# A change to a kernel

A Trainium2 kernel in raw Bass. Each change is traced through the code before it is run; then its result is given, and at the end why.

## The inputs

From the reference program:

~~~python
kernel_name = 'mk_seq_preln_d2_jaxref_r8_4417a1'
~~~

The reference program's inputs, by name, type and shape:

~~~text
L0_attn_x: float32 [2, 1024, 128]
L0_attn_ln1_g: float32 [2, 128]
L0_attn_ln1_b: float32 [2, 128]
L0_attn_ln2_g: float32 [2, 128]
L0_attn_ln2_b: float32 [2, 128]
L0_attn_wq: float32 [2, 128, 128]
L0_attn_bq: float32 [2, 128]
L0_attn_wk: float32 [2, 128, 128]
L0_attn_bk: float32 [2, 128]
L0_attn_wv: float32 [2, 128, 128]
L0_attn_bv: float32 [2, 128]
L0_attn_wo: float32 [2, 128, 128]
L0_attn_w1: float32 [2, 128, 512]
L0_attn_b1: float32 [2, 512]
L0_attn_w2: float32 [2, 512, 128]
L0_ffn_wqkv: float32 [2, 128, 1536]
L0_ffn_q_scale: float32 [2, 64]
L0_ffn_k_scale: float32 [2, 64]
L0_ffn_wo: float32 [2, 512, 128]
L0_ffn_ln_g: float32 [2, 128]
L0_ffn_ln_b: float32 [2, 128]
L0_ffn_w1: float32 [2, 128, 682]
L0_ffn_b1: float32 [2, 682]
L0_ffn_w2: float32 [2, 341, 128]
L0_ffn_b2: float32 [2, 128]
L1_attn_qkv_w: float32 [128, 384]
L1_attn_qkv_b: float32 [384]
L1_attn_rq_w: float32 [128, 32]
L1_attn_rq_b: float32 [32]
L1_attn_rkv_w: float32 [128, 64]
L1_attn_rkv_b: float32 [64]
L1_attn_rout_w: float32 [32, 128]
L1_attn_rout_b: float32 [128]
L1_attn_out_w: float32 [128, 128]
L1_attn_out_b: float32 [128]
L1_attn_gl_w: float32 [8, 1]
L1_attn_gr_w: float32 [8, 1]
L1_ffn_Wr: float32 [128, 64]
L1_ffn_br: float32 [64]
L1_ffn_Wup: float32 [64, 128, 32]
L1_ffn_bup: float32 [64, 32]
L1_ffn_Wgate: float32 [64, 128, 32]
L1_ffn_bgate: float32 [64, 32]
L1_ffn_Wdown: float32 [64, 32, 128]
L1_ffn_bdown: float32 [64, 128]
~~~

## The kernel

This version passes the check below. Parts that the changes do not touch are left out, as marked.

~~~python
from contextlib import ExitStack
import numpy as np
import concourse.bass as bass
from concourse import mybir
P = 128
T = 2048
SEQ = 1024
NB = T // SEQ
NT = T // P
TPS = SEQ // P
CH = 512
NCH = T // CH
LAYERS = 2
# ... lines 14 to 19 left out
E = 64
EH = 32
GROUP = 64
NGRP = T // GROUP
BUDGET = NGRP * 16
EBLK = E * EH // P
# ... lines 26 to 31 left out
ds = bass.ds
def build(nc, a, out):
    ctx = ExitStack()
    with ctx, nc.allow_non_contiguous_dma(reason="biases as columns, one element per partition"):
        def sb(name, shape, dt=F32, stack=ctx):
            return stack.enter_context(nc.sbuf_tensor(name, shape, dt))
        groups = {}
        def sems(phase, names, stack=ctx):
            if (phase, stack) not in groups:
                groups[phase, stack] = [stack.enter_context(nc.semaphore(f"{phase}_{n}")) for n in names.split()]
            return groups[phase, stack]
# ... lines 43 to 49 left out
        def chain(eng, sem, base=0):
# ... lines 51 to 57 left out
        X = sb("X", [P, T])
        H = sb("H", [P, T])
        XL = sb("XL", [P, T])
# ... lines 61 to 68 left out
        loaded, turned, kept, made = sems("start", "loaded turned kept made")
        with ExitStack() as st:
            xtok = sb("xtok", [P, NT, P], stack=st)
            with nc.Block() as block:
                @block.sync
                def _(sp):
                    sp.dma_start(ident[:], a["c_ident"]).then_inc(loaded, 16)
                    sp.dma_start(xtok[:], a["L0_attn_x"].rearrange("b (n p) d -> p (b n) d", p=P)).then_inc(loaded, 16)
                @block.vector
                def _(dve):
# ... lines 79 to 84 left out
                    dve.wait_ge(loaded, 32)
                    dve.tensor_copy(identb[:], ident[:]).then_inc(made, 1)
                    for c in range(NCH):
                        dve.wait_ge(turned, c + 1)
                        dve.tensor_copy(X[:, cs(c)], bank[c]).then_inc(kept, 1)
                @block.tensor
                def _(pe):
                    pe.wait_ge(loaded, 32)
# ... lines 93 to 97 left out
        def layer_norm(tag, src, dst, gain=None, bias=None, loads=None, shift=False, add=None):
            g = loaded, moved, mean_rdy, centred, squared, var_rdy, std_rdy, inv, spread, scaled, normed = sems(
# ... lines 100 to 102 left out
            with ExitStack() as st:
# ... lines 104 to 110 left out
                with nc.Block() as block:
                    if loads is not None:
                        @block.sync
                        def _(sp):
                            total[0] = loads(sp, loaded)
                            sp.wait_ge(loaded, total[0])
                    @block.vector
                    def _(dve):
# ... lines 119 to 128 left out
                        if gain is not None and loads is not None:
                            dve.wait_ge(loaded, total[0])
# ... lines 131 to 140 left out
                    def _(act):
                        if shift:
                            for c in range(NCH):
                                o = c * CH + (1 if c * CH % SEQ == 0 else 0)
                                act.activation(hs[HALF:P, o:(c + 1) * CH], src[HALF:P, o - 1:(c + 1) * CH - 1], ACT.Copy).then_inc(moved, 1)
# ... lines 146 to 174 left out
        def project_add(tag, weights, sources, dst):
            g = summed, added = sems("project", "summed added")
            with nc.Block() as block:
# ... lines 178 to 184 left out
                def _(dve):
                    for c in range(NCH):
                        dve.wait_ge(summed, c + 1)
                        dve.tensor_tensor(dst[:, cs(c)], dst[:, cs(c)], bank[c], ALU.add).then_inc(added, 1)
            clear(g)
        def attention(tag, kind, units, heads, width, scale, Q, K, V, q_heads, mask, result, bias):
            g = (ready, copied, staged, scored, maxed, shifted, exped, turned, kept, mixed, summed, inverted, normed,
                 back, stored, valued, out_kept, out_turned) = sems(
# ... lines 193 to 201 left out
            with ExitStack() as st:
# ... lines 203 to 243 left out
                with nc.Block() as block:
                    @block.gpsimd
                    def _(pool):
                        pool.memset(qt[:] if kind == "heads" else qz[:], 0.0).then_inc(ready, 1)
                        n0 = 1
                        if kind == "band":
                            pool.memset(pr[:], 0.0).then_inc(ready, 1)
                            n0 += 1
                        if kind == "heads":
                            pool.memset(vz[:], 0.0).then_inc(ready, 1)
                            pool.wait_ge(ready, 2)
                            pool.memset(vz[:, :, :, :].rearrange("p k o (h w) -> p (k o) h w", h=per)[:, :, :, VW // 2:VW // 2 + width], 1.0).then_inc(ready, 1)
                            n0 += 2
                        pool.wait_ge(ready, n0)
                        def tile(n, first):
                            if kind == "heads":
                                pool.wait_ge(copied, n + 1)
                            for k in range(units):
                                if not first:
                                    pool.wait_ge(scored, (n - 1) * units + k + 1)
                                if kind == "full":
                                    last = pool.tensor_copy(qz[64 * k:64 * k + 64, k, 0, :], Q[64 * k:64 * k + 64, ds(n * P, P)])
                                elif kind == "band":
                                    v = qz[:, k, :, :].rearrange("p (b o) n -> p b o n", o=2)
                                    pool.tensor_copy(v[0:64, :, 0, :], Q[0:64, 2 * k:2 * k + 2, ds(n * P, P)]).then_inc(staged, 1)
                                    last = pool.tensor_copy(v[64:128, :, 1, :], Q[64:128, 2 * k:2 * k + 2, ds(n * P, P)])
                                else:
                                    last = pool.tensor_tensor(
                                        qz[:, k, :, :], qt[:, k, :].unsqueeze(1).broadcast_to([P, per, P]),
                                        q_heads.unsqueeze(2).broadcast_to([P, per, P]), ALU.mult)
                                last.then_inc(staged, 1)
                                if kind == "heads":
                                    if not first:
                                        pool.wait_ge(mixed, (n - 1) * units + k + 1)
                                    pool.tensor_copy(vz[:, k, :, :].rearrange("p o (h w) -> p o h w", h=per)[:, :, :, 0:width],
                                                     V[:, ds(n * P, 2 * P)].rearrange("p (o h d) -> p o h d", o=2, d=width)[:, :, k * per:(k + 1) * per, :]).then_inc(valued, 1)
# ... lines 280 to 284 left out
                    def _(pe):
# ... lines 286 to 360 left out
                        run(pe, lambda: pe.wait_ge(ready, 1), scores, turn, behind)
# ... lines 362 to 366 left out
                    def _(dve):
                        def shift(n, k, U, early):
# ... lines 369 to 382 left out
                            if kind == "band":
                                dve.tensor_tensor(sh[:, b, :, :].rearrange("p (a h) n -> p a h n", h=2), sview(b),
                                                  m.unsqueeze(3).broadcast_to([P, 2, 2, keys]), ALU.subtract).then_inc(shifted, 1)
# ... lines 386 to 394 left out
                        def norm(n):
# ... lines 396 to 412 left out
                            dve.tensor_tensor(osb[:, :].rearrange("p (h w) -> p h w", w=width), o[:, :, 0:width],
                                              su[:].unsqueeze(2).broadcast_to([P, heads, width]), ALU.mult).then_inc(normed, 1)
# ... lines 415 to 421 left out
                    def _(act):
                        def keep(n, k, U, first):
# ... lines 424 to 433 left out
                            act.activation(pt[:, k % 2, :], psb[:, 4:6, :].rearrange("p a n -> p (a n)"), ACT.Copy).then_inc(kept, 1)
# ... lines 435 to 445 left out
                        def keep_out(n):
                            act.wait_ge(mixed, (n + 1) * units)
                            act.activation(ot[:], psb[:, 6, 0:units * VW], ACT.Copy).then_inc(out_kept, 1)
                        def store(n):
                            act.wait_ge(back, n + 1)
                            if turns > 1:
                                act.activation(result[:, :, ds(n * P, P)], bank[7].rearrange("p (j n) -> p j n", n=P), ACT.Copy).then_inc(stored, 1)
                            else:
                                act.activation(result[:, ds(n * P, P)], psb[:, 7, 0:P], ACT.Identity, bias=bias).then_inc(stored, 1)
                        def begin():
                            if kind == "band":
                                act.wait_ge(ready, 2)
                            elif kind == "heads":
                                act.wait_ge(ready, 1)
                        def fetch(n):
                            act.activation(qt[:], Q[:, :, ds(n * P, P)], ACT.Copy).then_inc(copied, 1)
                        def tile(n, first, last):
                            U = n * units
                            for k in range(units):
                                if kind == "heads" and k == 0 and not last:
                                    act.wait_ge(staged, (n + 1) * units)
                                    fetch(n + 1)
                                keep(n, k, U + k, first)
                                if k + 2 < units:
                                    exp(n, k + 2, U + k + 2, False)
                                elif not last:
                                    exp(n + 1, k + 2 - units, U + k + 2, False)
# ... lines 473 to 488 left out
        with ExitStack() as st:
# ... lines 490 to 496 left out
            with nc.Fori(0, LAYERS) as l:
                def row(name, l=l):
                    return a[name][ds(l, 1), :]
                def loads(sp, sem, l=l):
                    parts = [(rot[:], a["c_rot"])]
# ... lines 502 to 507 left out
                    for d, s in parts:
                        sp.dma_start(d, s).then_inc(sem, 16)
                    return 16 * len(parts)
                layer_norm("n1", H, XL, g1[:, 0:1], b1n[:, 0:1], loads)
                with ExitStack() as sa:
# ... lines 513 to 517 left out
                    g = qk_rdy, qk_out, v_rdy, v_out = sems("A1", "qk_rdy qk_out v_rdy v_out", st)
                    with nc.Block() as block:
                        @block.tensor
                        def _(pe):
                            for c in range(NCH):
                                for i, w in enumerate((wq, wk)):
# ... lines 524 to 526 left out
                                    pe.matmul(bank[n % 4], w[:], XL[:, cs(c)], start=True, stop=True).then_inc(qk_rdy, 1)
# ... lines 528 to 542 left out
                        def _(act):
                            for c in range(NCH):
                                act.wait_ge(v_rdy, c + 1)
                                act.activation(V3[:, c * 8:(c + 1) * 8, 0:DH], bank[4 + c].rearrange("p (g w) -> p g w", w=DH),
                                               ACT.Copy).then_inc(v_out, 1)
# ... lines 548 to 551 left out
                g = hid_rdy, scaled, sig_rdy, hid_out, sum_rdy, added = sems("A4", "hid_rdy scaled sig_rdy hid_out sum_rdy added", st)
                with ExitStack() as sa, nc.Block() as block:
# ... lines 554 to 556 left out
                    def _(pe):
# ... lines 558 to 562 left out
                        for u in range(4 * NCH):
# ... lines 564 to 566 left out
                            pe.matmul(bank[u % 4], w1[:, j * P:(j + 1) * P], XL[:, cs(c)], start=True, stop=True).then_inc(hid_rdy, 1)
# ... lines 568 to 580 left out
                    def _(dve):
                        dve.tensor_scalar(bhs[:], bh[:], 1.702, None, ALU.mult).then_inc(scaled, 1)
                        def add(c):
                            dve.wait_ge(sum_rdy, 4 * c + 4)
                            dve.tensor_tensor(H[:, cs(c)], H[:, cs(c)], bank[4 + c], ALU.add).then_inc(added, 1)
# ... lines 586 to 597 left out
        with ExitStack() as st:
# ... lines 599 to 616 left out
            def ffn_weights(l):
                parts = [(w1[:], a["L0_ffn_w1"][ds(l, 1)].rearrange("a p n -> (a p) n")),
# ... lines 619 to 627 left out
            def issue(sp, sem, parts):
                for d, s in parts:
                    sp.dma_start(d, s).then_inc(sem, 16)
                return 16 * len(parts)
            layer_norm("n3", X, H, add=H, loads=lambda sp, sem: issue(
                sp, sem, [(raw[:], a["c_xpos"].rearrange("p (q s n) -> p q s n", q=2, s=2)), (mraw[:], a["c_band"])] + attention_weights(0)))
            with nc.Fori(0, LAYERS) as l:
                with ExitStack() as sa:
# ... lines 636 to 639 left out
                    g = (loaded, moved, zeroed, staged, made, squared, v_kept, summed, rooted, inv, roped, unit, turned, q_kept, k_kept,
                         dstep, scaled) = sems("F1", "loaded moved zeroed staged made squared v_kept summed rooted inv roped unit "
                                               "turned q_kept k_kept dstep scaled", st)
                    with ExitStack() as sc, nc.Block() as block:
# ... lines 644 to 653 left out
                        def _(sp, l=l):
                            sp.wait_ge(loaded, issue(sp, loaded, ffn_weights(l)))
                        @block.gpsimd
                        def _(pool):
                            pool.memset(KT[:, :, 0:P], 0.0)
                            pool.memset(V3[:, 0:1, :, :], 0.0).then_inc(zeroed, 1)
                            def finish(n, o, first):
                                pool.wait_ge(roped, n + 1)
                                pool.tensor_tensor(rs[:, o, :], rs[:, o, :], rc[:, o, :], ALU.add).then_inc(unit, 1)
                                pool.wait_ge(unit, 2 * n + 1)
# ... lines 664 to 666 left out
                                pool.tensor_tensor(ru[:, o, :].rearrange("p (h d) -> p h d", d=DH), rs[:, o, :].rearrange("p (h d) -> p h d", d=DH),
                                                   rn[:, o, :].unsqueeze(2).broadcast_to([P, 2 * HEADS, DH]), ALU.mult).then_inc(unit, 1)
# ... lines 669 to 674 left out
                        def _(pe):
# ... lines 676 to 685 left out
                            def turn(n, o, first):
                                pe.wait_ge(unit, 2 * n + 2)
# ... lines 688 to 705 left out
                        def _(dve):
# ... lines 707 to 718 left out
                            def rope(n, o, first):
                                dve.wait_ge(squared, n + 1)
                                if not first:
                                    dve.wait_ge(unit, 2 * n - 2)
# ... lines 723 to 742 left out
                        def _(act):
                            v = H[HALF:P, :].rearrange("p (b n) -> p b n", b=NB)
                            w = hs[HALF:P, :].rearrange("p (b n) -> p b n", b=NB)
                            act.activation(w[:, :, 1:SEQ], v[:, :, 0:SEQ - 1], ACT.Copy).then_inc(moved, 1)
                            def stage(n, o):
                                act.activation(hst[:, o, :], hs[:, ds(n * P, P)], ACT.Copy).then_inc(staged, 1)
                            def tile(n, o, first, last):
                                act.wait_ge(made, n + 1)
                                if not first:
                                    act.wait_ge(summed, n - 1)
                                act.activation(sq[:, o, :], psb[:, 2 * o:2 * o + 2, :].rearrange("p a n -> p (a n)"), ACT.Square).then_inc(squared, 1)
                                act.activation(V[:, ds((n + 1) * HD, HD)], bank[4], ACT.Copy).then_inc(v_kept, 1)
                                if not last:
                                    stage(n + 2, o)
                                act.wait_ge(summed, n + 1)
                                act.activation(rn[:, o, :], rn[:, o, :], ACT.Sqrt).then_inc(rooted, 1)
                            def keep(n):
                                act.wait_ge(turned, n + 1)
                                act.activation(QT[:, :, ds(n * P, P)], bank[5].rearrange("p (j n) -> p j n", n=P), ACT.Copy).then_inc(q_kept, 1)
                                act.activation(KT[:, :, ds(P + n * P, P)], bank[6].rearrange("p (j n) -> p j n", n=P), ACT.Copy).then_inc(k_kept, 1)
# ... lines 763 to 783 left out
                layer_norm("n4", H, XL, lg[:, 0:1], lb[:, 0:1], shift=True,
                           loads=lambda sp, sem, l=l: issue(sp, sem, attention_weights((l + 1) % LAYERS)))
                g = a_rdy, g_rdy, gelu_rdy, hid_out, sum_rdy, added = sems("F4", "a_rdy g_rdy gelu_rdy hid_out sum_rdy added", st)
                with ExitStack() as sa, nc.Block() as block:
# ... lines 788 to 792 left out
                    def _(pe):
# ... lines 794 to 798 left out
                        for u in range(NU):
# ... lines 800 to 803 left out
                            pe.matmul(psb[0:m, 2 * (u % 2), :], w1[:, FFN_HID + o:FFN_HID + o + m], XL[:, cs(c)], start=True, stop=True).then_inc(g_rdy, 1)
                            pe.matmul(psb[0:m, 2 * (u % 2) + 1, :], w1[:, o:o + m], XL[:, cs(c)], start=True, stop=True).then_inc(a_rdy, 1)
# ... lines 806 to 818 left out
                    def _(dve):
                        def add(c):
                            dve.wait_ge(sum_rdy, NJ * c + NJ)
                            dve.scalar_tensor_tensor(out=H[:, cs(c)], in0=bank[4 + c], scalar=bo[:, 0:1], in1=H[:, cs(c)],
                                                     op0=ALU.add, op1=ALU.add).then_inc(added, 1)
# ... lines 824 to 839 left out
        with ExitStack() as st:
# ... lines 841 to 858 left out
            def loads(sp, sem):
                parts = [(wqkv[:], a["L1_attn_qkv_w"]), (wrq[:], a["L1_attn_rq_w"]), (wrkv[:], a["L1_attn_rkv_w"]),
# ... lines 861 to 869 left out
                for d, s in parts:
                    sp.dma_start(d, s).then_inc(sem, 16)
                return 16 * len(parts)
            layer_norm("n5", X, XL, loads=loads, add=H)
            with ExitStack() as sa:
# ... lines 875 to 879 left out
                g = loaded, picked, qk_rdy, qk_out, upper, rest, q_rdy, k_rdy, q_kept, k_kept, v_rdy, v_out, rq_rdy, rq_out, zeroed = sems(
                    "G1", "loaded picked qk_rdy qk_out upper rest q_rdy k_rdy q_kept k_kept v_rdy v_out rq_rdy rq_out zeroed", st)
                with ExitStack() as sc, nc.Block() as block:
# ... lines 883 to 888 left out
                    def _(sp):
                        sp.dma_start(mraw[:], a["c_local"]).then_inc(loaded, 16)
                    @block.tensor
                    def _(pe):
                        def project(c):
                            for i in range(2):
# ... lines 895 to 897 left out
                                pe.matmul(bank[i], wqkv[:, i * P:(i + 1) * P], XL[:, cs(c)], start=True, stop=True).then_inc(qk_rdy, 1)
                            if c:
                                pe.wait_ge(rq_out, c)
                            pe.matmul(psb[0:LD, 2, :], wrq[:], XL[:, cs(c)], start=True, stop=True).then_inc(rq_rdy, 1)
                            if c:
                                pe.wait_ge(v_out, c)
                            for j in range(4):
                                last = pe.matmul(psb[:, 3, j * P:(j + 1) * P], XL[:, (4 * c + j) * P:(4 * c + j + 1) * P],
# ... lines 906 to 919 left out
                        pe.wait_ge(picked, 1)
# ... lines 921 to 925 left out
                    def _(dve):
# ... lines 927 to 946 left out
                        dve.wait_ge(loaded, 16)
# ... lines 948 to 959 left out
                    def _(act):
                        act.activation(repr_[:, :, :].rearrange("p a n -> p (a n)"), rep[:], ACT.Copy).then_inc(picked, 1)
                        def keep(c):
                            for u in range(NU):
                                n = NU * c + u
                                act.wait_ge(q_rdy, n + 1)
                                act.activation(QX[:, u, cs(c)], bank[4 + n % 2], ACT.Copy).then_inc(q_kept, 1)
                        for c in range(NCH):
                            for i in range(2):
# ... lines 969 to 973 left out
                                act.activation(hi[:, c % 2, i, :], qk[:, c % 2, i, :], ACT.Copy).then_inc(upper, 1)
                            act.wait_ge(v_rdy, c + 1)
                            act.activation(V[:, P + c * CH:P + (c + 1) * CH], bank[3], ACT.Copy).then_inc(v_out, 1)
# ... lines 977 to 981 left out
            g = (loaded, dstep, pooled, proj, keyed, valued, scored, shifted, exped, turned, kept, mixed, normed, back) = sems(
                "G3", "loaded dstep pooled proj keyed valued scored shifted exped turned kept mixed normed back", st)
            with ExitStack() as sa, nc.Block() as block:
# ... lines 985 to 998 left out
                def _(sp):
                    sp.dma_start(mraw[:], a["c_latent"]).then_inc(loaded, 16)
                @block.vector
                def _(dve):
                    step = chain(dve, dstep)
                    y = XL[:, :].rearrange("p (b l o) -> p b l o", b=NB, o=POOL)
# ... lines 1005 to 1008 left out
                    dve.wait_ge(loaded, 16)
# ... lines 1010 to 1012 left out
                    dve.tensor_tensor(rkz[:, :, :, :], rk[:, :].rearrange("p (b l) -> p b l", b=NB).unsqueeze(2).broadcast_to([LD, NB, LH, LAT]),
                                      hm[0:LD, 0:LH].unsqueeze(1).unsqueeze(3).broadcast_to([LD, NB, LH, LAT]), ALU.mult).then_inc(keyed, 1)
# ... lines 1015 to 1018 left out
                    for b in range(NB):
                        dve.wait_ge(scored, b + 1)
                        step(dve.tensor_reduce(mx[:], sview, AX, ALU.max))
                        dve.tensor_tensor(sh[:, :, :, :].rearrange("p t h n -> p (t h) n"), sview,
                                          mx[:].unsqueeze(2).broadcast_to([P, TPS * LH, LAT]), ALU.subtract).then_inc(shifted, 1)
# ... lines 1024 to 1030 left out
                        dve.tensor_tensor(on[:, :, :].rearrange("p t (h d) -> p (t h) d", d=DH),
                                          psb[:, 6, 0:TPS * LD].rearrange("p (g d) -> p g d", d=DH),
                                          sm[:].unsqueeze(2).broadcast_to([P, TPS * LH, DH]), ALU.mult).then_inc(normed, 1)
# ... lines 1034 to 1088 left out
            g = rem_rdy, rem, gate_rdy, gate, diff, prod, mixd, out_rdy, added = sems("G4", "rem_rdy rem gate_rdy gate diff prod mixd out_rdy added", st)
            with ExitStack() as sa, nc.Block() as block:
# ... lines 1091 to 1105 left out
                def _(dve):
# ... lines 1107 to 1118 left out
                        dve.tensor_tensor(D[:, cs(c)], D[:, cs(c)], R[:, cs(c)], ALU.add).then_inc(mixd, 1)
                    for c in range(NCH):
                        dve.wait_ge(out_rdy, c + 1)
                        dve.scalar_tensor_tensor(out=X[:, cs(c)], in0=bank[c], scalar=bout[:, 0:1], in1=X[:, cs(c)],
                                                 op0=ALU.add, op1=ALU.add).then_inc(added, 1)
                @block.scalar
                def _(act):
                    for c in range(NCH):
# ... lines 1127 to 1137 stand in the diff
            FS2 = sb("M_FS2", [P, T], F32R, stack=st)
            g = (loaded, load0, load1, up_rdy, gate_rdy, silu, biased, gated, logit, rstep, exped, scored, turned, halved, kept,
                 compared, summed, turned_g, rowed, written, spread, less, tied, counted, chosen, denom, inverted, spread_d, upper,
                 weighted) = sems(
                "M0", "loaded load0 load1 up_rdy gate_rdy silu biased gated logit rstep exped scored turned halved kept "
                "compared summed turned_g rowed written spread less tied counted chosen denom inverted spread_d upper weighted", st)
            load = (load0, load1)
            half_steps, p = [], 1
# ... lines 1146 to 1164 left out
                return m[:, :, :, 0, :], m[:, :, :, 1, :], e
            NL = 4
            with ExitStack() as sa, nc.Block() as block:
                ST = sb("M_ST", [E, T], stack=sa)
                FAB = sb("M_FAB", [P, 2, T], stack=sa)
                lg = FAB[:, 1, 0:NT * E].rearrange("p (t e) -> p t e", e=E)
                Gb = H
                less_b = SAB[:, :, :].rearrange("p a n -> p (a n)").bitcast(BF16).rearrange("p (a n) -> p a n", a=2)
# ... lines 1173 to 1248 stand in the diff
                        pe.wait_ge(tied, m + 1)
# ... lines 1250 to 1255 stand in the diff
                                         start=True, stop=True)
                    last.then_inc(denom, 1)
                    pe.wait_ge(inverted, 1)
                    for c in range(NCH):
                        pe.matmul(psb[0:E, c, :], rowsel[:, c, 0:E], FAB[:, 0, 0:CH], start=True, stop=True).then_inc(spread_d, 1)
                @block.scalar
                def _(act):
                    def unit(i, o, c, first):
                        u = (2 * i + o) * NCH + c
                        act.wait_ge(up_rdy, u + 1)
                        act.activation(hall[:, ds((2 * i + o) * T + c * CH, CH)], bank[6], ACT.Silu, bias=bu[:, o:o + 1]).then_inc(silu, 1)
                        act.wait_ge(gate_rdy, u + 1)
                        if not first:
                            act.wait_ge(gated, u - 1)
                        act.activation(tt[:, c % 2, :], bank[7], ACT.Identity, bias=bg[:, o:o + 1]).then_inc(biased, 1)
                    def pair(i, first):
                        for o in range(2):
                            for c in range(NCH):
                                unit(i, o, c, first and o == 0 and c < 2)
# ... lines 1275 to 1278 left out
                    act.activation(ST[:, :], psb[0:E, 2:6, :].rearrange("p a n -> p (a n)"), ACT.Copy).then_inc(kept, 1)
                    with act.Fori(1, PAIRS) as i:
                        pair(i, False)
                    for c in range(NCH):
                        act.wait_ge(weighted, c + 1)
                        act.activation(FS2[0:E, cs(c)], FSF[:, cs(c)], ACT.Copy).then_inc(upper, 1)
                @block.gpsimd
                def _(pool):
                    def pair(i):
                        for o in range(2):
                            for c in range(NCH):
                                u = (2 * i + o) * NCH + c
                                u8 = o * NCH + c
                                h = hall[:, ds((2 * i + o) * T + c * CH, CH)]
                                pool.wait_ge(biased, u + 1)
                                pool.wait_ge(silu, u + 1)
                                pool.tensor_tensor(tick[:, u8:u8 + 1], eps[:], eps[:], ALU.mult)
                                pool.tensor_tensor(h, h, tt[:, c % 2, :], ALU.mult).then_inc(gated, 1)
                    with pool.Fori(0, PAIRS) as i:
                        pair(i)
                @block.vector
                def _(dve):
# ... lines 1301 to 1307 stand in the diff
                    step(dve.tensor_reduce(m1[:], lg, AX, ALU.max))
                    step(dve.tensor_tensor(lg, lg, m1[:].unsqueeze(2).broadcast_to([P, NT, E]), ALU.subtract))
                    dve.wait_ge(exped, 1)
                    step(dve.tensor_reduce(m1[:], lg, AX, ALU.add))
                    step(dve.reciprocal(m1[:], m1[:]))
                    dve.tensor_tensor(lg, lg, m1[:].unsqueeze(2).broadcast_to([P, NT, E]), ALU.mult).then_inc(scored, 1)
                    dve.wait_ge(turned, 1)
# ... lines 1315 to 1346 left out
                    dve.tensor_copy(GT[:], psb[0:NGRP, 4, 0:E]).then_inc(rowed, 1)
# ... lines 1348 to 1353 left out
                    for m in range(NT):
# ... lines 1355 to 1363 left out
                        dve.scalar_tensor_tensor(out=tied_b[:, m % 2, :], in0=Gb[:, m * P:w], scalar=s, in1=tri[:],
# ... lines 1365 to 1367 left out
                    step(dve.scalar_tensor_tensor(out=w2.rearrange("p (q e) -> p q e", e=E),
                                                  in0=psb[0:E, 0:4, :].rearrange("p a (q e) -> p (a q) e", e=E), scalar=float(BUDGET),
                                                  in1=ident[0:E, 0:E].unsqueeze(1).broadcast_to([E, NGRP, E]), op0=ALU.is_lt, op1=ALU.mult))
                    step(dve.tensor_reduce(need[:, 2:3], w2, AX, ALU.add))
                    step(dve.tensor_scalar(need[:, 4:5], need[:, 2:3], 0.0, BIG, ALU.is_equal, ALU.mult))
                    step(dve.tensor_scalar(qi[:], qi[:], need[:, 2:3], None, ALU.is_equal))
                    step(dve.tensor_tensor(qi[:], qi[:], Gm[:], ALU.mult))
                    step(dve.tensor_reduce(need[:, 0:1], qi[:], AX, ALU.add))
# ... lines 1376 to 1381 left out
                    step(dve.tensor_tensor_scan(w3, onesf[:, 0:1].broadcast_to([E, T]), w2, 0.0, ALU.mult, ALU.add))
# ... lines 1383 to 1387 left out
                    dve.reciprocal(FAB[:, 0, 0:CH], FAB[:, 0, 0:CH]).then_inc(inverted, 1)
                    for c in range(NCH):
                        dve.wait_ge(spread_d, c + 1)
                        if c == 0:
                            dve.wait_ge(chosen, 1)
                        dve.tensor_tensor(FSF[:, cs(c)], w1[:, cs(c)], psb[0:E, c, :], ALU.mult).then_inc(weighted, 1)
                    for c in range(NCH):
# ... lines 1395 to 1426 stand in the diff
                        pe.wait_ge(hid, u + 1)
                        pe.matmul(bank[4 + c], wd[:, o, :], hb[:, c % 2, :], start=False, stop=True, skip_group_check=True).then_inc(down_n, 1)
                    def pair(i, first):
                        for o in range(2):
                            for c in range(NCH):
                                u = (2 * i + o) * NCH + c
                                if c == 0:
                                    pe.wait_ge(picked, 2 * i + o + 1)
                                if not (first and o == 0 and c < 2):
                                    pe.wait_ge(hid, u - 1)
                                pe.matmul(bank[c % 2], selr[:, o, :], FS2[:, cs(c)], start=True, stop=True).then_inc(fs_rdy, 1)
                                if c:
# ... lines 1439 to 1458 stand in the diff
                @block.vector
                def _(dve):
                    def pair(i, first):
                        for o in range(2):
                            for c in range(NCH):
                                u = (2 * i + o) * NCH + c
                                dve.wait_ge(fs_rdy, u + 1)
                                if not (first and o == 0 and c < 2):
                                    dve.wait_ge(down_n, u - 1)
                                dve.tensor_tensor(hb[:, c % 2, :], hall[:, ds((2 * i + o) * T + c * CH, CH)], bank[c % 2],
                                                  ALU.mult).then_inc(hid, 1)
                    pair(0, True)
                    with dve.Fori(1, PAIRS) as i:
                        pair(i, False)
                    dve.wait_ge(down_n, EBLK * NCH)
                    for c in range(NCH):
                        dve.tensor_tensor(X[:, cs(c)], X[:, cs(c)], bank[4 + c], ALU.add).then_inc(added, 1)
            clear(g)
        g = turned, kept, stored = sems("end", "turned kept stored")
        with ExitStack() as st, nc.Block() as block:
            xtok = sb("ytok", [P, NT, P], stack=st)
            @block.tensor
            def _(pe):
                for c in range(NCH):
                    for j in range(4):
                        n = 4 * c + j
                        last = pe.transpose(psb[:, c, j * P:(j + 1) * P], X[:, n * P:(n + 1) * P], ident[:])
# ... lines 1486 to 1498 left out
def constants():
    f = np.float32
    c = {"c_ident": np.eye(P, dtype=f)}
    freqs = (f(2.0) ** np.linspace(0.0, np.log2(10.0 / 2.0), 16).astype(f)).astype(f)
    coords = (1.0 + np.arange(SEQ)).astype(f)
    rad = ((coords[:, None] * freqs).astype(f) * f(np.pi)).astype(f)
    first, second = np.tile(np.cos(rad), (1, 2)), np.tile(np.sin(rad), (1, 2))
    rot = np.ones((SEQ, 64), f)
    rot[:, :32] = second + first * np.where(np.arange(32) % 2 == 0, f(-1), f(1))
    c["c_rot"] = np.ascontiguousarray(np.tile(rot, (1, 2)).T)
    half = np.arange(0, 64, 2).astype(f)
    inv = (f(1.0) / (f(10000.0) ** (half / f(64)))).astype(f)
    t = np.arange(SEQ).astype(f)
    fr = t[:, None] * inv[None, :]
    fr = np.concatenate([fr, fr], -1)
    base = ((half + f(0.4 * 64)) / f(1.4 * 64)).astype(f)
    sc = (base[None, :] ** ((t - SEQ // 2) / f(32))[:, None]).astype(f)
    sc = np.concatenate([sc, sc], -1)
    sgn = np.where(np.arange(64) < 32, f(-1), f(1))
    tabs = [np.cos(fr) * sc, np.sin(fr) * sc * sgn, np.cos(fr) / sc, np.sin(fr) / sc * sgn]
    c["c_xpos"] = np.ascontiguousarray(np.stack([x.reshape(TPS, P, 64).transpose(1, 0, 2).reshape(P, TPS * 64) for x in tabs], 1)
                                       .reshape(P, 4 * TPS * 64).astype(f))
    i = np.arange(P)[:, None]
    j = np.arange(192)[None, :] - 64
    ok = (j <= i) & (i - j <= 64)
    m = np.stack([ok & (j >= 0), ok])
    c["c_band"] = np.where(m, f(0), f(NEG)).astype(f).transpose(1, 0, 2)[:, :, None, :].repeat(2, 2).reshape(P, 2 * 384)
    j = np.arange(256)[None, :] - P
    ok = (j < i) & (i - j <= P) & (j > -P)
    m = np.stack([ok & (j >= 0), ok])
    c["c_local"] = np.where(m, f(0), f(NEG)).astype(f).transpose(1, 0, 2)[:, :, None, :].repeat(2, 2).reshape(P, 2 * 512)
    q = (np.arange(TPS)[None, :] * P + np.arange(P)[:, None]) // POOL
    m = np.arange(LAT)[None, None, :] < q[:, :, None]
    c["c_latent"] = np.where(m, f(0), f(NEG)).astype(f)[:, :, None, :].repeat(4, 2).reshape(P, TPS * 4 * LAT)
    c["c_heads"] = (np.arange(P)[:, None] // 8 == np.arange(16)[None, :]).astype(f)
    row, src = np.arange(P), np.arange(P)
    parts = []
    for copies in ((0, 1), (2, 3), (0, 2), (1, 3)):
        for u in range(4):
            feature = 32 * u + 8 * (row // 32) + row % 8
            parts.append((src[:, None] == feature[None, :]) & np.isin(row // 8 % 4, copies)[None, :])
# ... lines 1540 to 1546 stand in the diff
_INS = ['L0_attn_x', 'L0_attn_ln1_g', 'L0_attn_ln1_b', 'L0_attn_ln2_g', 'L0_attn_ln2_b', 'L0_attn_wq', 'L0_attn_bq', 'L0_attn_wk',
        'L0_attn_bk', 'L0_attn_wv', 'L0_attn_bv', 'L0_attn_wo', 'L0_attn_w1', 'L0_attn_b1', 'L0_attn_w2', 'L0_ffn_wqkv',
        'L0_ffn_q_scale', 'L0_ffn_k_scale', 'L0_ffn_wo', 'L0_ffn_ln_g', 'L0_ffn_ln_b', 'L0_ffn_w1', 'L0_ffn_b1', 'L0_ffn_w2',
        'L0_ffn_b2', 'L1_attn_qkv_w', 'L1_attn_qkv_b', 'L1_attn_rq_w', 'L1_attn_rq_b', 'L1_attn_rkv_w', 'L1_attn_rkv_b',
        'L1_attn_rout_w', 'L1_attn_rout_b', 'L1_attn_out_w', 'L1_attn_out_b', 'L1_attn_gl_w', 'L1_attn_gr_w', 'L1_ffn_Wr',
        'L1_ffn_br', 'L1_ffn_Wup', 'L1_ffn_bup', 'L1_ffn_Wgate', 'L1_ffn_bgate', 'L1_ffn_Wdown', 'L1_ffn_bdown']
_OUTS = [((2, 1024, 128), 'float32')]
def kernel(**inputs):
# ... lines 1555 to 1569 left out
~~~

## The check

Each version is built for the chip and then run in the instruction-level simulator with its race detector on. The run must end, and the outputs must be finite and agree with the reference within bounds. A version can fail by a data race, a semaphore race, a deadlock, NaN or inf, wrong values, a read of memory that it has not written, or a refusal by the build. The simulator fills memory that was never written with NaN and refuses most reads of bytes that still belong to an earlier tile.

## Change 1, to the kernel above

~~~diff
--- before.py
+++ after.py
@@ -1127,11 +1127,34 @@
                         act.wait_ge(gate_rdy, c + 1)
                         act.activation(gt[:, cs(c)], bank[4 + c], ACT.Sigmoid).then_inc(gate, 1)
             clear(g)
-        layer_norm("n6", X, XL)
         scratch = nc.dram_tensor("group_sums", [T], F32, kind="Internal").ap()
         BIG = 3e38
         PAIRS = EBLK // 2
         with ExitStack() as st:
+            wr = sb("M_wr", [P, E], stack=st)
+            br = sb("M_br", [P, E], stack=st)
+            qi = sb("M_qi", [E, NGRP], stack=st)
+            tri = sb("M_tri", [P, P], stack=st)
+            wu, wg = (sb(f"M_{n}", [P, 2, P], stack=st) for n in ("wu", "wg"))
+            bu, bg = (sb(f"M_{n}", [P, 2], stack=st) for n in ("bu", "bg"))
+            bd = sb("M_bd", [E, P], stack=st)
+            wd = sb("M_wd", [P, 2, P], stack=st)
+            sel = sb("M_sel", [P, 2, P], stack=st)
+            def up_weights(b, o):
+                return [(wu[:, o, :].rearrange("p (e h) -> p e h", h=EH), a["L1_ffn_Wup"][ds(4 * b, 4)].rearrange("e d h -> d e h")),
+                        (wg[:, o, :].rearrange("p (e h) -> p e h", h=EH), a["L1_ffn_Wgate"][ds(4 * b, 4)].rearrange("e d h -> d e h")),
+                        (bu[:, o:o + 1], a["L1_ffn_bup"].rearrange("e (h o) -> (e h) o", o=1)[ds(b * P, P), :]),
+                        (bg[:, o:o + 1], a["L1_ffn_bgate"].rearrange("e (h o) -> (e h) o", o=1)[ds(b * P, P), :])]
+            def down_weights(b, o):
+                return [(wd[:, o, :], a["L1_ffn_Wdown"][ds(4 * b, 4)].rearrange("e h d -> (e h) d")),
+                        (sel[:, o, :], a["c_select"][:, ds(b * P, P)])]
+            def issue(sp, sem, parts):
+                for d, s in parts:
+                    sp.dma_start(d, s).then_inc(sem, 16)
+                return 16 * len(parts)
+            layer_norm("n6", X, XL, loads=lambda sp, sem: issue(
+                sp, sem, [(wr[:], a["L1_ffn_Wr"]), (br[:], a["L1_ffn_br"].rearrange("(o e) -> o e", o=1).broadcast_to([P, E])),
+                          (qi[:], a["c_ranks"]), (tri[:], a["c_before"])] + up_weights(0, 0) + up_weights(1, 1)))
             hall = sb("M_hall", [P, EBLK * T], stack=st)
             SAB = sb("M_SAB", [P, 2, SEQ], stack=st)
             FSF = SAB[0:E, :, :].rearrange("p a n -> p (a n)")
@@ -1173,76 +1196,60 @@
                 tied_b = sb("M_tied", [P, 2, P], BF16, stack=sa)
                 onesb = sb("M_onesb", [P, E], BF16, stack=sa)
                 onesf = sb("M_onesf", [E, E], stack=sa)
-                tri = sb("M_tri", [P, P], stack=sa)
-                wr = sb("M_wr", [P, E], stack=sa)
-                br = sb("M_br", [P, E], stack=sa)
                 m1 = sb("M_m1", [P, NT], stack=sa)
                 G = sb("M_G", [E, NGRP], stack=sa)
                 Gm = sb("M_Gm", [E, NGRP], stack=sa)
                 GT = sb("M_GT", [NGRP, E], stack=sa)
                 Gc = sb("M_Gc", [P, NT], stack=sa)
                 need = sb("M_need", [E, 6], stack=sa)
-                qi = sb("M_qi", [E, NGRP], stack=sa)
-                wu, wg = (sb(f"M_{n}", [P, 2, P], stack=sa) for n in ("wu", "wg"))
-                bu, bg = (sb(f"M_{n}", [P, 2], stack=sa) for n in ("bu", "bg"))
                 tt = sb("M_tt", [P, 2, CH], stack=sa)
                 tick = sb("M_tick", [P, 2 * NCH], stack=sa)
                 @block.sync
                 def _(sp):
-                    sp.dma_start(wr[:], a["L1_ffn_Wr"]).then_inc(loaded, 16)
-                    sp.dma_start(br[:], a["L1_ffn_br"].rearrange("(o e) -> o e", o=1).broadcast_to([P, E])).then_inc(loaded, 16)
-                    sp.dma_start(qi[:], a["c_ranks"]).then_inc(loaded, 16)
-                    sp.dma_start(tri[:], a["c_before"]).then_inc(loaded, 16)
-                    def fetch(i, first):
+                    issue(sp, loaded, [(bd[:], a["L1_ffn_bdown"])] + down_weights(0, 0) + down_weights(1, 1))
+                    with sp.Fori(1, PAIRS) as i:
                         for o in range(2):
-                            b = 2 * i + o
-                            if not first:
-                                sp.wait_ge(biased, (b - 1) * NCH)
-                            for d, s in ((wu[:, o, :].rearrange("p (e h) -> p e h", h=EH), a["L1_ffn_Wup"][ds(4 * b, 4)].rearrange("e d h -> d e h")),
-                                         (wg[:, o, :].rearrange("p (e h) -> p e h", h=EH), a["L1_ffn_Wgate"][ds(4 * b, 4)].rearrange("e d h -> d e h")),
-                                         (bu[:, o:o + 1], a["L1_ffn_bup"].rearrange("e (h o) -> (e h) o", o=1)[ds(b * P, P), :]),
-                                         (bg[:, o:o + 1], a["L1_ffn_bgate"].rearrange("e (h o) -> (e h) o", o=1)[ds(b * P, P), :])):
-                                sp.dma_start(d, s).then_inc(load[o], 16)
-                    fetch(0, True)
-                    with sp.Fori(1, PAIRS) as i:
-                        fetch(i, False)
+                            sp.wait_ge(biased, (2 * i + o - 1) * NCH)
+                            issue(sp, load[o], up_weights(2 * i + o, o))
                     sp.wait_ge(rowed, 1)
                     sp.dma_start(scratch.rearrange("(q e) -> q e", e=E), GT[:]).then_inc(written, 16)
                     sp.wait_ge(written, 16)
                     sp.dma_start(Gb[:], scratch.rearrange("(o n) -> o n", o=1).broadcast_to([P, T])).then_inc(spread, 16)
+                    sp.wait_ge(loaded, 16 * 5)
                 @block.tensor
                 def _(pe):
-                    def unit(i, o, c, first):
+                    def unit(i, o, c, first, early=False):
                         u = (2 * i + o) * NCH + c
-                        if c == 0:
-                            pe.wait_ge(load[o], (i + 1) * NL * 16)
+                        if c == 0 and not early:
+                            pe.wait_ge(load[o], i * NL * 16)
                         if not first:
                             pe.wait_ge(silu, u)
                         pe.matmul(bank[6], wu[:, o, :], XL[:, cs(c)], start=True, stop=True).then_inc(up_rdy, 1)
                         if not first:
                             pe.wait_ge(biased, u)
                         pe.matmul(bank[7], wg[:, o, :], XL[:, cs(c)], start=True, stop=True).then_inc(gate_rdy, 1)
-                    def block4(i, o, first):
+                    def block4(i, o):
                         for c in range(NCH):
-                            unit(i, o, c, first and c == 0)
-                    pe.wait_ge(loaded, 64)
+                            unit(i, o, c, False)
                     for t in range(NT):
                         last = pe.matmul(psb[:, t // 8, (t % 8) * E:(t % 8 + 1) * E], XL[:, t * P:(t + 1) * P], wr[:], start=True, stop=True)
                     last.then_inc(logit, 1)
-                    block4(0, 0, True)
+                    for c in range(2):
+                        unit(0, 0, c, c == 0, True)
                     pe.wait_ge(scored, 1)
                     for t in range(NT):
                         last = pe.transpose(psb[0:E, 2 + t // 4, (t % 4) * P:(t % 4 + 1) * P], lg[:, t, :], ident[:])
                     last.then_inc(turned, 1)
-                    block4(0, 1, False)
-                    with pe.Fori(1, PAIRS - 1) as i:
+                    for u in range(2, 2 * NCH):
+                        unit(0, u // NCH, u % NCH, False, True)
+                    with pe.Fori(1, PAIRS - 2) as i:
                         for o in range(2):
-                            block4(i, o, False)
+                            block4(i, o)
                     pe.wait_ge(summed, 1)
                     pe.transpose(psb[0:NGRP, 4, 0:E], G[:], ident[0:E, 0:E]).then_inc(turned_g, 1)
                     for m in range(NT):
                         if m % 2 == 0:
-                            unit(PAIRS - 1, m // 2 // NCH, m // 2 % NCH, False)
+                            unit(PAIRS - 2, m // 2 // NCH, m // 2 % NCH, False)
                         pe.wait_ge(less, 2 * m + 2)
                         for c in range(NCH):
                             last = pe.matmul(psb[0:E, c, :], onesb[:], less_b[:, m % 2, cs(c)], start=(m == 0), stop=False, skip_group_check=True)
@@ -1250,6 +1257,8 @@
                         last = pe.matmul(psb[0:E, m // 4, (m % 4) * P:(m % 4 + 1) * P], onesb[:], tied_b[:, m % 2, :],
                                          start=False, stop=(m == NT - 1), skip_group_check=True)
                         last.then_inc(counted, 1)
+                    for o in range(2):
+                        block4(PAIRS - 1, o)
                     pe.wait_ge(chosen, 1)
                     for c in range(NCH):
                         last = pe.matmul(psb[32 * c:32 * c + 32, 4, :], onesf[:, 0:32], FSF[:, cs(c)],
@@ -1301,7 +1310,6 @@
                     step = chain(dve, rstep)
                     dve.memset(onesb[:], 1.0)
                     step(dve.memset(onesf[:], 1.0))
-                    dve.wait_ge(loaded, 64)
                     dve.wait_ge(logit, 1)
                     step(dve.tensor_tensor(lg, psb[:, 0:2, :].rearrange("p a (t e) -> p (a t) e", e=E),
                                            br[:, :].unsqueeze(1).broadcast_to([P, NT, E]), ALU.add))
@@ -1395,32 +1403,20 @@
                         dve.wait_ge(upper, c + 1)
                         dve.tensor_tensor(FS2[E:P, cs(c)], FSF[:, cs(c)], FS2[0:E, cs(c)], ALU.subtract)
             clear(g)
-            NL = 1
-            g = (ready, load0, load1, picked, fs_rdy, hid, down_n, added) = sems("M3", "ready load0 load1 picked fs_rdy hid down_n added", st)
+            NL = 2
+            g = (load0, load1, picked, fs_rdy, hid, down_n, added) = sems("M3", "load0 load1 picked fs_rdy hid down_n added", st)
             load = (load0, load1)
             with ExitStack() as sa, nc.Block() as block:
-                wd = sb("M_wd", [P, 2, P], stack=sa)
-                sel = sb("M_sel", [P, EBLK * P], stack=sa)
                 selr = sb("M_selr", [P, 2, P], F32R, stack=sa)
-                bd = sb("M_bd", [E, P], stack=sa)
                 hb = sb("M_hb", [P, 2, CH], stack=sa)
                 @block.sync
                 def _(sp):
-                    sp.dma_start(bd[:], a["L1_ffn_bdown"]).then_inc(ready, 16)
-                    for i in range(2):
-                        sp.dma_start(sel[i * E:(i + 1) * E, :], a["c_select"]).then_inc(ready, 16)
-                    def fetch(i, first):
+                    with sp.Fori(1, PAIRS) as i:
                         for o in range(2):
-                            b = 2 * i + o
-                            if not first:
-                                sp.wait_ge(down_n, (b - 1) * NCH)
-                            sp.dma_start(wd[:, o, :], a["L1_ffn_Wdown"][ds(4 * b, 4)].rearrange("e h d -> (e h) d")).then_inc(load[o], 16)
-                    fetch(0, True)
-                    with sp.Fori(1, PAIRS) as i:
-                        fetch(i, False)
+                            sp.wait_ge(down_n, (2 * i + o - 1) * NCH)
+                            issue(sp, load[o], down_weights(2 * i + o, o))
                 @block.tensor
                 def _(pe):
-                    pe.wait_ge(ready, 48)
                     for c in range(NCH):
                         pe.matmul(bank[4 + c], bd[:], FSF[:, cs(c)], start=True, stop=True, skip_group_check=True)
                     def down(u, c, o):
@@ -1439,20 +1435,20 @@
                                     down(u - 1, c - 1, o)
                                 elif not (first and o == 0):
                                     down(u - 1, NCH - 1, 1 - o)
-                                if c == 0:
-                                    pe.wait_ge(load[o], (i + 1) * 16)
+                                if c == 0 and not first:
+                                    pe.wait_ge(load[o], i * NL * 16)
                     pair(0, True)
                     with pe.Fori(1, PAIRS) as i:
                         pair(i, False)
                     down(EBLK * NCH - 1, NCH - 1, 1)
                 @block.scalar
                 def _(act):
-                    act.wait_ge(ready, 48)
                     def pair(i, first):
                         for o in range(2):
                             if not first:
+                                act.wait_ge(load[o], i * NL * 16)
                                 act.wait_ge(fs_rdy, (2 * i + o - 1) * NCH)
-                            act.activation(selr[:, o, :], sel[:, ds((2 * i + o) * P, P)], ACT.Copy).then_inc(picked, 1)
+                            act.activation(selr[:, o, :], sel[:, o, :], ACT.Copy).then_inc(picked, 1)
                     pair(0, True)
                     with act.Fori(1, PAIRS) as i:
                         pair(i, False)
@@ -1540,7 +1536,7 @@
     c["c_parts"] = np.concatenate(parts, 1).astype(f)
     c["c_quads"] = (np.arange(P)[:, None] // 32 == np.arange(4)[None, :]).astype(f)
     c["c_same"] = (np.arange(P)[:, None] // 8 == np.arange(P)[None, :] // 8).astype(f)
-    c["c_select"] = (np.arange(E)[:, None] == np.arange(E * EH)[None, :] // EH).astype(f)
+    c["c_select"] = np.tile((np.arange(E)[:, None] == np.arange(E * EH)[None, :] // EH).astype(f), (2, 1))
     c["c_before"] = (np.arange(P)[:, None] < np.arange(P)[None, :]).astype(f)
     c["c_ranks"] = np.tile(np.arange(1, NGRP + 1).astype(f), (E, 1))
     return {k: np.ascontiguousarray(v) for k, v in c.items()}
~~~

### Trace

1. The hunks in order.
   - Hunk 1 (before M0): `layer_norm("n6", X, XL)` moves inside the `st` stack and gains `loads`. `wr`, `br`, `qi`, `tri`, `wu`, `wg`, `bu`, `bg`, `bd`, `wd` and `sel` are allocated in `st`. Helpers `up_weights`, `down_weights` and `issue` are added.
   - Hunk 2 (M0 allocation, sync, tensor): the old allocations and loads go. Sync loads `bd` and the first two `wd`/`sel` slots on `loaded`, then loops over later up weights on `load[o]`. PE wait values become `i * NL * 16`. Two units run before `scored` instead of four. The loop becomes `pe.Fori(1, PAIRS - 2)`, and the m loop carries pair `PAIRS - 2`.
   - Hunk 3: two `block4(PAIRS - 1, o)` calls follow the m loop (banks 6, 7).
   - Hunk 4: `dve.wait_ge(loaded, 64)` goes.
   - Hunk 5 (M3): `ready` goes, `NL = 2`, and `wd` and `sel` are double-buffered on `load[o]`.
   - Hunk 6: PE and ACT wait values on `load[o]` in M3.
   - Hunk 7: `c_select` is tiled to 128 rows.

2. Constants: `EBLK` = 64*32/128 = 16, `PAIRS` = 8, `NCH` = 4, `NT` = 16. Units number u = 0..63, four per block.

3. Space in M0, in bytes per partition.
   - X, H, XL 24576; hall 131072; SAB 8192; FS2 8192; ST 8192; FAB 16384: 196608.
   - tied_b 512, onesb 128, onesf 256, tri 512, wr and br 512, m1 64, G and Gm 256, GT 256, Gc 64, need 24, qi 128: 199320.
   - wu and wg 2048, bu and bg 16, tt 4096, tick 32: 205512.
   - The new bd, wd and sel add 2560: 208072. ident and identb add about 768: 208840.
   - The Trainium skill gives about 208 KiB usable, so about 4,000 bytes remain for the allocations left out (lines 61 to 68). Only an unseen 4 to 6.5 KiB of tensors would break this. No overflow shows.

4. Preloads in n6. `issue` returns 16 * (4 + 4 + 4) = 192, and `sp.wait_ge(loaded, total[0])` in `layer_norm` holds sync until all twelve DMAs land. This wait is inside the block that ends before M0 opens. The removed waits `pe.wait_ge(loaded, 64)` and `dve.wait_ge(loaded, 64)` covered `wr`, `br`, `qi` and `tri`, which are now in that list under the same names. Slot 0 holds block 0 and slot 1 holds block 1, as `unit(..., early=True)` assumes. Redefining `issue` in `build` is harmless because the earlier lambdas already ran.

5. `loaded` in M0: 1 + 2 + 2 DMAs give 80, and sync ends with `sp.wait_ge(loaded, 16 * 5)`. M3 uses `bd`, `wd` and `sel` only after that block. `sel[:, o, :]` is [128, 128] from the tiled `c_select` columns `ds(b * P, P)`. Shapes match.

6. `load[o]` in M0. At i = 1 sync issues four DMAs per slot, reaching 64, and PE waits `1 * 4 * 16` = 64. At i = 2 another 64 meets 128. The next batch cannot start before `biased` shows that the slot's block was consumed. The counts agree.

7. Is the sync loop compatible with the shortened PE loop? Sync runs, for i = 1..7 and o = 0, 1:
   `sp.wait_ge(biased, (2 * i + o - 1) * NCH)`
   - i = 1: 4, 8.
   - i = 3: 20, 24.
   - i = 6: 44, 48.
   - i = 7: 52, 56.
   Only after all of these does it reach `sp.wait_ge(rowed, 1)`, the `scratch` store and the broadcast into `Gb` with `.then_inc(spread, 16)`.

8. `biased` rises by one per unit in ACT's `unit`, after `up_rdy` and `gate_rdy` from PE, so its supply is bounded by the units PE has issued.
   - Early: units 0 and 1, then 2..7.
   - `pe.Fori(1, PAIRS - 2)` runs i = 1..5: blocks 2..11, units 8..47. `biased` can reach 48.
   - Then `pe.wait_ge(summed, 1)` and the G transpose.
   - m = 0: `unit(6, 0, 0, False)` is u = 48, taking `biased` to 49 at most. Then `pe.wait_ge(less, 2)`.
   - Units 49, 50, 51 come at m = 2, 4, 6, each behind `less` 4, 8, 12.
   In the old code the loop was `Fori(1, 7)`, i = 1..6, units up to 55: `biased` reached 56 before the m loop, exactly sync's last demand.

9. Can `less` reach 2 without sync's last loop trip? The lines incrementing `less` are left out (1348 to 1363). `less` counts the comparisons that fill `less_b`, and the printed neighbour reads `in0=Gb[:, m * P:w]`. `Gb` is `H`, and in M0 its group sums come only from sync's broadcast, which signals `spread`. Nothing else printed supplies that data. A correct comparison must follow `spread`; otherwise the version that passes would compare stale `H` in a race. So `less` depends on `spread`.

10. The cycle:
   - sync at i = 7, o = 0 waits `biased` >= 52;
   - `biased` stands at 49, because ACT needs unit 49 from PE;
   - PE at m = 0 waits `less` >= 2;
   - DVE needs `Gb`, hence `spread`;
   - `spread` comes from the DMA after sync's loop.
   Could sync reach the scratch store another way? Its instructions are in program order and the store is placed after the `with sp.Fori(1, PAIRS)` body. Could ACT supply more `biased`? Its loop waits `up_rdy` for u + 1, which PE has not issued. No exit exists, and timing does not matter.

11. The reduced early section: two units, then `pe.wait_ge(scored, 1)`. ACT's order around exp is in lines 1275 to 1278, left out. If exp sat after four units, that would block too, but those lines cannot decide it. PSUM banks there do not clash: units use 6 and 7, logits 0 and 1, transposes 2 to 5.

12. M3. Slot fills wait `down_n` >= 4 at i = 1, o = 0, and PE issues the fourth down in block 1, which uses preloaded slot 1. ACT waits `load[o]` >= 32 before reading `sel`, and PE also waits 32 before `wd`. At o = 1 the demand `down_n` >= 8 is met by the down at block 2, c = 0, after `picked` 3 from slot 0. No cycle there.

13. Weighing: the space margin and preload order raise no fault. The moved pair is the deciding one: sync still fetches pair 7 before publishing the group sums, while pair 6 has moved behind those sums. Steps 8 to 10 block on every schedule, at sync's wait for 52. The forecast is a deadlock in M0.

Verdict before the run: it deadlocks (chance of passing: 3 in 100).

### Result

The version deadlocked.

~~~text
DeadlockException: Deadlock detected!
simulate(): machine quiescent with 52 timeline(s) still parked — deadlock:
  core 0 I-4704: parked on SemWait { wait: SyncWait { sync_type: semaphore, id: 238, ant_name: Some("M0_less"), wait_mode: sem_ge_imm, wait_value: Some(2), wait_reg: None }, receive_overhead_ns: 29 }
  core 0 I-5089: parked on SemWait
~~~

## Trying a fix

Step 10 found this cycle. I-4704, parked on `M0_less` with wait value 2, fits PE's `pe.wait_ge(less, 2 * m + 2)` at m = 0. The message is cut after I-5089's `SemWait`. Its 52 counts parked timelines, not the `biased` demand.

~~~diff
--- before.py
+++ after.py
@@ -1208,5 +1208,5 @@
                 def _(sp):
                     issue(sp, loaded, [(bd[:], a["L1_ffn_bdown"])] + down_weights(0, 0) + down_weights(1, 1))
-                    with sp.Fori(1, PAIRS) as i:
+                    with sp.Fori(1, PAIRS - 1) as i:
                         for o in range(2):
                             sp.wait_ge(biased, (2 * i + o - 1) * NCH)
@@ -1216,4 +1216,7 @@
                     sp.wait_ge(written, 16)
                     sp.dma_start(Gb[:], scratch.rearrange("(o n) -> o n", o=1).broadcast_to([P, T])).then_inc(spread, 16)
+                    for o in range(2):
+                        sp.wait_ge(biased, (2 * (PAIRS - 1) + o - 1) * NCH)
+                        issue(sp, load[o], up_weights(2 * (PAIRS - 1) + o, o))
                     sp.wait_ge(loaded, 16 * 5)
                 @block.tensor
~~~

The shortened sync loop asks for at most 48 `biased`, which PE supplies before the m loop. The broadcast is then issued, and the waits for 52 and 56 are met by units 51 and 55 inside that loop. Each `load[o]` still ends at 7 * 64 = 448, and no space is added. The printed M3 counts agree; the remaining risk is a fault that the deadlock hid in M0's left-out lines or in M3. Chance of passing: 90 in 100.

The patched version passed the check.

The run confirms that M0 and M3 complete with outputs inside the bounds; the patched version was not run on a chip. The patch cures the fault: pair 7's fetch now stands behind the broadcast that frees its supply. In the changed code 52 was never reachable before `spread`, and the patch keeps the rest of the change. The sync loop in M3 has no release behind it and needs no mending.

## Why change 1 failed

The deciding rule comes from the code: a queue's instructions stand in order, and no wait can be met by work that stands behind a wait depending on it. Before the change, PE's longer loop supplied 56 `biased` ahead of the m loop, so sync reached its store. The Trainium skill's page on debugging hangs lists unsatisfiable semaphore waits as a cause of hangs, so a chip would hang too.

The trace in hindsight. The trace's forecast was right, and steps 7 to 10 decided it. The old supply of 56 met sync's last demand with nothing to spare, so moving a single pair behind the group sums was enough.

Step 9 rested on left-out lines for the link from `less` to `spread`. The first run's parked wait fits it, and the pass after moving only sync's last fetch supports it. Steps 3 and 11 also leaned on left-out lines. The runs show that the allocation fits. The first run had already passed the `scored` wait, and the patched version keeps the two early units, which settles step 11. Its pass also bears out steps 4 to 6 and 12 for the simulator. No second fault appeared.

To carry over. When work on one queue is moved behind a wait, recount the largest semaphore value it can supply before that wait. Compare it with every wait that another queue must pass before it issues what releases the first one, especially a prefetch loop standing ahead of a result's store.
